# A change to a kernel

A Trainium2 kernel in Tile. Each change is traced through the code before it is run; then its result is given, and at the end why.

## The inputs

The reference program's inputs, by name, type and shape:

~~~text
x: float32 [4096, 256]
adj: float32 [4096, 4096]
L0_gnn_W: float32 [256, 256]
L0_gnn_b: float32 [256]
L0_gnn_a: float32 [8, 64]
L1_gnn_weight: float32 [256, 256]
L1_gnn_bias: float32 [256]
L2_gnn_W1: float32 [64, 256]
L2_gnn_W2: float32 [64, 64]
L2_gnn_W3: float32 [64, 256]
L2_gnn_U1: float32 [2, 256, 256]
L2_gnn_U2: float32 [2, 256, 256]
L2_gnn_ln_g: float32 [256]
L2_gnn_ln_b: float32 [256]
L3_gnn_W: float32 [512, 256]
L3_gnn_b: float32 [256]
~~~

## The kernel

This version passes the check below. Parts that the changes do not touch are left out, as marked.

~~~python
import math
from contextlib import ExitStack
import concourse.bass as bass
import concourse.tile as tile
from concourse import mybir
from concourse._compat import with_exitstack
# ... lines 7 to 12 stand in the diff
AX = mybir.AxisListType
PSUM = bass.MemoryType.PSUM
DRAM = bass.MemoryType.DRAM
P = 128
EPS = 1e-5
TOP_P = 0.9
BIG = 2.0 ** 100
LOG_LIFT = 0.6418538861723947
LEAST_BITS = 0x38000000
FREE_BITS = 27
QUANTILE = (0.000390757, -0.00995808, 0.0915907, -0.0693084, -4.75469)
# ... lines 24 to 26 left out
def row_broadcast(v, n):
    return bass.AP(tensor=v.tensor, offset=v.offset, ap=[[0, P], [1, n]])
class Net:
    def __init__(self, ctx, tc, args, out):
        self.ctx, self.tc, self.nc, self.out = ctx, tc, tc.nc, out
        self.__dict__.update(args)
        self.N, self.D = self.x.shape
        self.NB = self.N // P
        assert self.D == 256 and self.N % 1024 == 0 and self.N <= 4096
        self.rows = lambda a: a.rearrange("(b p) d -> p b d", p=P)
    def constants(self):
        nc = self.nc
        pool = self.ctx.enter_context(self.tc.tile_pool(name="const", bufs=1))
        self.ident = pool.tile([P, P], F32, name="ident")
        make_identity(nc, self.ident)
        self.eps = pool.tile([P, 1], F32, name="eps")
        nc.vector.memset(self.eps, EPS)
        self.deg = pool.tile([P, self.NB], F32, name="deg")
        self.X = pool.tile([P, self.NB, self.D], F32, name="X")
    def layernorm(self, pool, dst, src, gain=None, bias=None):
        nc = self.nc
        n = src.shape[1]
        stats = pool.tile([P, n, nc.vector.BN_STATS_DIM], F32, name="ln_stats")
        mv = pool.tile([P, n, nc.vector.BN_AGGR_DIM], F32, name="ln_mv")
        rstd = pool.tile([P, n], F32, name="ln_rstd")
        for q in range(n):
            nc.vector.bn_stats(stats[:, q, :], src[:, q, :])
            nc.vector.bn_aggr(mv[:, q, :], stats[:, q, :])
        std = pool.tile([P, n], F32, name="ln_std")
        nc.scalar.activation(std, mv[:, :, 1], AF.Sqrt, bias=self.eps)
        nc.vector.reciprocal(rstd, std)
        for q in range(n):
            nc.vector.tensor_scalar(dst[:, q, :], src[:, q, :], mv[:, q, 0:1], rstd[:, q:q + 1],
                                    op0=ALU.subtract, op1=ALU.mult)
            if gain is not None:
                nc.vector.tensor_mul(dst[:, q, :], dst[:, q, :], gain)
                nc.vector.tensor_add(dst[:, q, :], dst[:, q, :], bias)
    def transposed(self, psum, pool, src, name, bufs=2, out=None):
        nc = self.nc
        n = src.shape[1]
        if out is None:
            out = pool.tile([P, 2, n * P], F32, name=name, bufs=bufs)
        for c in range(2):
            ps = psum.tile([P, 512], F32, name="ps_tp")
            for q in range(n):
                nc.tensor.transpose(ps[:, q * P:(q + 1) * P], src[:, q, c * P:(c + 1) * P], self.ident)
            nc.scalar.copy(out[:, c, :], ps[:, :n * P])
        return out
    def load_w(self, pool, w, name):
        t = pool.tile([P, w.shape[0] // P, w.shape[1]], F32, name=name)
        self.nc.scalar.dma_start(t, w.rearrange("(c p) m -> p c m", p=P))
        return t
    def load_row(self, pool, v, name):
        n = v.shape[0]
# ... lines 81 to 94 stand in the diff
        C1 = C + 1
        IT = 512
        Q = IT // P
        G = min(8, NB)
        with ExitStack() as ctx:
            pool = ctx.enter_context(tc.tile_pool(name="l0", bufs=1))
            work = ctx.enter_context(tc.tile_pool(name="l0w", bufs=2))
            nfa = pool.tile([P, NB, H, C1], F32, name="nfa")
            lp = pool.tile([P, NB, H], F32, name="lp")
            lc = pool.tile([P, NB, H], F32, name="lc")
            lc02 = pool.tile([P, NB, H], F32, name="lc02")
            xr = self.rows(self.x)
            for g in range(NB // 4):
                nc.sync.dma_start(X[:, 4 * g:4 * g + 4, :], xr[:, 4 * g:4 * g + 4, :])
            with ExitStack() as pre:
                wp = pre.enter_context(tc.tile_pool(name="l0pre", bufs=1))
                ps = pre.enter_context(tc.tile_pool(name="l0ps", bufs=2, space=PSUM))
                w0 = self.load_w(wp, self.w0t, "w0")
                b0 = self.load_row(wp, self.b0, "b0")
                a_bc = wp.tile([P, 2, H, C], F32, name="a_bc")
                for s in range(2):
                    nc.scalar.dma_start(
                        a_bc[:, s],
                        bass.AP(tensor=self.a0.tensor, offset=self.a0.offset + s * C,
                                ap=[[0, P], [2 * C, H], [1, C]]))
                nc.vector.memset(nfa[:, :, :, C:C1].rearrange("p b h c -> p b (h c)"), 1.0)
                for g in range(NB // 4):
                    xT = self.transposed(ps, wp, X[:, 4 * g:4 * g + 4, :], "xT")
                    for q in range(4):
                        b = 4 * g + q
                        pn = ps.tile([P, 512], F32, name="ps_nf")
                        for c in range(2):
                            nc.tensor.matmul(pn[:, :D], xT[:, c, q * P:(q + 1) * P], w0[:, c, :],
                                             start=(c == 0), stop=(c == 1))
                        nf = nfa[:, b, :, 0:C]
                        nc.vector.tensor_add(nf, pn[:, :D].rearrange("p (h c) -> p h c", h=H),
                                             b0.rearrange("p (h c) -> p h c", h=H))
                        for s, dst in ((0, lp), (1, lc)):
                            prod = wp.tile([P, H, C], F32, name="prod", bufs=2)
                            nc.vector.tensor_mul(prod, nf, a_bc[:, s])
                            nc.vector.tensor_reduce(dst[:, b, :], prod, AX.X, ALU.add)
                nc.vector.tensor_scalar_mul(lc02.rearrange("p b h -> p (b h)"),
                                            lc.rearrange("p b h -> p (b h)"), 0.2)
            penp = ctx.enter_context(tc.tile_pool(name="l0pen", bufs=6))
            ep = ctx.enter_context(tc.tile_pool(name="l0e", bufs=2))
            ps_bc = ctx.enter_context(tc.tile_pool(name="l0bc", bufs=2, space=PSUM))
            ps_o = ctx.enter_context(tc.tile_pool(name="l0o", bufs=2, space=PSUM))
            ps_t = ctx.enter_context(tc.tile_pool(name="l0t", bufs=1, space=PSUM))
            ps_z = ctx.enter_context(tc.tile_pool(name="l0z", bufs=1, space=PSUM))
            for it in range(self.N // IT):
                i0 = it * Q
                pens = []
                for g in range(NB // G):
                    t = penp.tile([P, G, IT], F32, name="pen")
                    for q in range(Q):
                        nc.sync.dma_start(t[:, :, q * P:(q + 1) * P],
                                          self.adjt[i0 + q, :, g * G:(g + 1) * G, :])
                    flat = t.rearrange("p g i -> p (g i)")
                    nc.vector.tensor_scalar(flat, flat, 0.0, -BIG, op0=ALU.is_equal, op1=ALU.mult)
                    pens.append(t)
                zs = work.tile([P, Q, H, C1], F32, name="zs", bufs=1)
                for q in range(Q):
                    pz = ps_z.tile([P, 512], F32, name="pz")
                    for jc in range(NB):
                        nc.tensor.matmul(pz[:, :H * C1], pens[jc // G][:, jc % G, q * P:(q + 1) * P],
# ... lines 160 to 165 stand in the diff
                def largest(h):
                    acc = work.tile([P, IT], F32, name="acc")
                    for jc in range(NB):
                        pen = pens[jc // G][:, jc % G, :]
                        if jc == 0:
                            nc.vector.tensor_scalar_add(acc, pen, lc[:, jc, h:h + 1])
                        else:
                            nc.vector.scalar_tensor_tensor(acc, pen, lc[:, jc, h:h + 1], acc,
                                                           op0=ALU.add, op1=ALU.max)
                    pt = ps_t.tile([P, 512], F32, name="pt")
                    for q in range(Q):
                        nc.tensor.transpose(pt[:, q * P:(q + 1) * P], acc[:, q * P:(q + 1) * P], self.ident)
                    m = work.tile([P, Q], F32, name="m")
                    nc.vector.tensor_reduce(m, pt.rearrange("p (q k) -> p q k", q=Q), AX.X, ALU.max)
                    lph = lp[:, i0:i0 + Q, h]
                    nc.vector.tensor_add(m, m, lph)
                    nc.vector.scalar_tensor_tensor(m, m, 0.2, m, op0=ALU.mult, op1=ALU.max)
                    nc.vector.tensor_max(m, m, hz)
                    parts = work.tile([P, 2, Q], F32, name="parts")
                    nc.vector.tensor_sub(parts[:, 0, :], lph, m)
                    nc.vector.scalar_tensor_tensor(parts[:, 1, :], lph, 0.2, m, op0=ALU.mult, op1=ALU.subtract)
                    e0 = work.tile([P, Q], F32, name="e0", bufs=3)
                    nc.vector.tensor_scalar(e0, m, -1.0, 0.0, op0=ALU.mult, op1=ALU.min)
                    nc.scalar.activation(e0, e0, AF.Exp)
                    bc = ps_bc.tile([P, 2, IT], F32, name="bc")
                    for s in range(2):
                        for q in range(Q):
                            nc.tensor.matmul(bc[:, s, q * P:(q + 1) * P],
                                             parts[:, s, q:q + 1].to_broadcast([P, P]), self.ident,
                                             start=True, stop=True)
                    return bc, e0
                def attend(h, bc, e0):
                    po = ps_o.tile([C1, IT], F32, name="po")
                    for g in range(NB // 2):
                        e1 = ep.tile([P, 2, IT], F32, name="e1", bufs=3)
                        e2 = ep.tile([P, 2, IT], F32, name="e2", bufs=2)
                        for k in range(2):
                            jc = 2 * g + k
                            nc.scalar.activation(e2[:, k, :], bc[:, 1, :], AF.Identity, bias=lc02[:, jc, h:h + 1])
                            nc.vector.scalar_tensor_tensor(e1[:, k, :], bc[:, 0, :], lc[:, jc, h:h + 1], e2[:, k, :],
                                                           op0=ALU.add, op1=ALU.max)
                        jc = 2 * g
                        pen = pens[jc // G][:, jc % G:jc % G + 2, :]
                        nc.vector.tensor_tensor(e1, e1, pen, ALU.min)
                        nc.scalar.activation(e1, e1, AF.Exp)
                        for k in range(2):
                            jc = 2 * g + k
                            nc.tensor.matmul(po, nfa[:, jc, h, :], e1[:, k, :],
                                             start=(jc == 0), stop=(jc == NB - 1))
                    oT = work.tile([C1, IT], F32, name="oT")
                    nc.scalar.copy(oT, po)
                    pt = ps_t.tile([P, 512], F32, name="pt")
                    for q in range(Q):
                        nc.tensor.transpose(pt[:, q * C1:(q + 1) * C1], oT[:, q * P:(q + 1) * P],
                                            self.ident[:C1, :C1])
                    o = work.tile([P, Q, C1], F32, name="o")
                    nc.vector.tensor_mul(o, zs[:, :, h, :], e0.unsqueeze(2).to_broadcast([P, Q, C1]))
                    nc.vector.tensor_add(o, o, pt[:, :Q * C1].rearrange("p (q c) -> p q c", q=Q))
                    r = work.tile([P, Q], F32, name="r")
                    nc.vector.reciprocal(r, o[:, :, C])
                    nc.vector.tensor_mul(y[:, :, h * C:(h + 1) * C], o[:, :, :C],
                                         r.unsqueeze(2).to_broadcast([P, Q, C]))
# ... lines 228 to 231 left out
                xs = X[:, i0:i0 + Q, :]
                nc.vector.tensor_add(xs, xs, y)
                self.layernorm(work, xs, xs)
    def layer1(self):
        nc, tc, NB, D, X = self.nc, self.tc, self.NB, self.D, self.X
        with ExitStack() as ctx:
            pool = ctx.enter_context(tc.tile_pool(name="l1", bufs=1))
            work = ctx.enter_context(tc.tile_pool(name="l1w", bufs=2))
            psum = ctx.enter_context(tc.tile_pool(name="l1ps", bufs=2, space=PSUM))
            w1 = self.load_w(pool, self.w1, "w1")
            bias = self.load_row(pool, self.b1, "bias1")
            diag = pool.tile([P, NB], F32, name="diag")
            with nc.allow_non_contiguous_dma(reason="the diagonal"):
                nc.scalar.dma_start(
# ... lines 246 to 253 stand in the diff
                    ps = psum.tile([P, 512], F32, name="ps_sup")
# ... lines 255 to 274 stand in the diff
        A = 64
        HALF = N // 2
        with ExitStack() as ctx:
            pool = ctx.enter_context(tc.tile_pool(name="l2", bufs=1))
            work = ctx.enter_context(tc.tile_pool(name="l2w", bufs=2))
            psum = ctx.enter_context(tc.tile_pool(name="l2ps", bufs=2, space=PSUM))
            ps1 = ctx.enter_context(tc.tile_pool(name="l2ps1", bufs=1, space=PSUM))
            dram = ctx.enter_context(tc.tile_pool(name="l2d", bufs=1, space=DRAM))
            w1 = self.load_w(pool, self.aw1t, "aw1")
            w3 = pool.tile([P, 2, 2, A], F32, name="aw3")
            w2 = pool.tile([A, 2, A], F32, name="aw2")
# ... lines 286 to 294 stand in the diff
            nc.vector.tensor_scalar_add(rdeg, self.deg, 1.0)
            nc.vector.reciprocal(rdeg, rdeg)
            start = pool.tile([P, 2], I32, name="start")
            nc.vector.memset(start[:, 0:1], LEAST_BITS)
            nc.vector.memset(start[:, 1:2], LEAST_BITS | 1 << (FREE_BITS - 1))
# ... lines 300 to 307 stand in the diff
                nc.vector.memset(cs[:, i:i + 1], v)
            spread = pool.tile([P, NB], F32, name="spread")
            hvar = pool.tile([P, NB], F32, name="hvar")
            qsp = pool.tile([P, NB], F32, name="qsp")
            lnr = pool.tile([P, NB], F32, name="lnr")
            Zs = pool.tile([P, NB], F32, name="Zs")
            above = pool.tile([P, NB], F32, name="above")
            cuts = pool.tile([P, NB], F32, name="cuts")
            hids = pool.tile([P, NB], F32, name="hids")
            ties = pool.tile([P, NB], F32, name="ties")
            M = N // 256
# ... lines 319 to 326 stand in the diff
                ws = work.tile([P, 4096], F32, name="e", bufs=3)
# ... lines 328 to 339 stand in the diff
                    self.transposed(psum, work, src[:, 4 * g:4 * g + 4, :], None, out=xT)
                    pk = psum.tile([P, 512], F32, name="ps_tp")
                    for c in range(2):
# ... lines 343 to 360 stand in the diff
                    nc.sync.dma_start(qd[:, g * 512:(g + 1) * 512], qs[:, g * 512:(g + 1) * 512])
# ... lines 362 to 380 stand in the diff
                nc.scalar.activation(lnr, lnr, AF.Identity, scale=0.5, bias=cs[:, 0:1])
# ... lines 382 to 392 stand in the diff
                    pl = psum.tile([P, 2, 512], F32, name="ps_logit", bufs=2)
                    for s in range(2):
                        nc.tensor.matmul(pl[:, s, :], q[s * A:(s + 1) * A, :],
                                         kT[s * A:(s + 1) * A, c * 512:(c + 1) * 512], start=True, stop=True)
                    to = e2[:, :, c * 512:(c + 1) * 512]
                    if exp:
                        nc.scalar.activation(to, pl, AF.Exp, accum_out=exp["sums"][:, c:c + 1])
                    else:
                        nc.scalar.copy(to, pl)
            def small(name, n=1, bufs=2):
                return work.tile([P, n], F32, name=name, bufs=bufs)
            def fma(out, x, scale, bias, func=AF.Identity):
                nc.scalar.activation(out, x, func, scale=scale, bias=bias)
                return out
            def scores(b, above):
                q = work.tile([P, P], F32, name="q", bufs=2)
                nc.sync.dma_start(q, qd[:, b * P:(b + 1) * P])
                e = work.tile([P, N], F32, name="e", bufs=3)
                zp = small("zp", HALF // 512)
                product(q, e, sums=zp)
                Z = Zs[:, b:b + 1]
                nc.vector.tensor_reduce(Z, zp, AX.X, ALU.add)
                t = small("t")
# ... lines 416 to 433 stand in the diff
                far = small("far", bufs=3)
                few = small("few")
                fma(few, ri, above, cs[:, 6:7], AF.Relu)
                fma(few, few, 1e9, cs[:, 9:10])
                fma(far, ri, above, cs[:, 10:11], AF.Square)
                fma(far, far, 1.0, few)
                fs = small("fs", 4)
                for s in range(2):
                    for i, f in ((0, AF.Relu), (2, AF.Sign)):
                        ja = work.tile([P, HALF], BF16, name="ja", bufs=1)
                        nc.scalar.activation(ja, e[:, s * HALF:(s + 1) * HALF], f, bias=nc1,
                                             accum_out=fs[:, i + s:i + s + 1])
                S1 = small("S1", bufs=3)
                n1 = small("n1")
                fma(n1, fs[:, 2:3], 0.5, cs[:, 7:8])
                fma(n1, fs[:, 3:4], 0.5, n1)
                fma(S1, n1, c1, fs[:, 0:1])
                fma(S1, S1, 1.0, fs[:, 1:2])
                c2 = small("c2", bufs=3)
                fma(c2, c1, 1.0, w)
                fma(c2, S1, ri, c2)
                g1 = small("g1", bufs=3)
                fma(g1, Z, -TOP_P, S1)
                return e, b, c1, c2, S1, g1, ri, w, far
            def nucleus(e, b, c1, c2, S1, g1, ri, w, far, evals):
                Z = Zs[:, b:b + 1]
                thr = small("thr")
                nc.scalar.mul(thr, Z, TOP_P)
                def evaluate(name, c):
                    S = small(name)
                    junk = work.tile([P, N], BF16, name="v", bufs=1)
                    nc.vector.scalar_tensor_tensor(junk, e, c, e, op0=ALU.is_ge, op1=ALU.mult, accum_out=S)
                    return S
                def refined(k, S0, g0, c, ri):
                    ic, gw, sq = small(f"ic{k}"), small(f"gw{k}"), small(f"sq{k}")
                    nc.vector.reciprocal(ic, c)
                    nc.scalar.mul(gw, g0, ic)
                    nc.scalar.activation(sq, gw, AF.Square)
                    fma(sq, sq, 1.0, cs[:, 11:12])
                    nc.scalar.mul(sq, sq, ri)
                    def now(S):
                        d, to = small(f"d{k}"), small(f"ri{k}")
                        nc.vector.scalar_tensor_tensor(d, S, S0, ic, op0=ALU.subtract, op1=ALU.mult)
                        nc.vector.tensor_scalar(d, d, gw, -1.0, op0=ALU.mult, op1=ALU.mult)
# ... lines 478 to 482 left out
                c = small("c3")
                nc.vector.scalar_tensor_tensor(c, c1, 0.3, c2, op0=ALU.mult, op1=ALU.max)
                low = small("low")
                nc.scalar.mul(low, c, 0.3)
                hi = small("hi")
                if evals == 1:
                    c_w = small("c_w")
                    fma(c_w, c, 1.0, w)
                    S = evaluate("S2", c)
                    nc.vector.scalar_tensor_tensor(hi, S, ri, c_w, op0=ALU.mult, op1=ALU.add)
                    nc.vector.tensor_scalar(hi, hi, low, far, op0=ALU.max, op1=ALU.mult)
                else:
                    now = refined(2, S1, g1, c, ri)
                    S2 = evaluate("S2", c)
                    ri = now(S2)
# ... lines 498 to 503 left out
                    ri = now(S3)
# ... lines 505 to 509 left out
                for s in range(2):
                    v = work.tile([P, HALF], F32, name="v", bufs=1)
                    ec = e[:, s * HALF:(s + 1) * HALF]
                    nc.vector.scalar_tensor_tensor(v, ec, hi, ec, op0=ALU.is_lt, op1=ALU.mult,
                                                   accum_out=sb[:, s:s + 1])
# ... lines 515 to 561 left out
            def settled():
# ... lines 563 to 579 left out
                pt = psum.tile([P, 512], F32, name="ps_tp")
# ... lines 581 to 583 left out
                pt = psum.tile([P, 512], F32, name="ps_tp")
                nc.tensor.transpose(pt[:1, :NB], each, self.ident[:NB, :NB])
                row = work.tile([1, NB + 1], I32, name="row", bufs=1)
# ... lines 587 to 589 left out
            def exact_scores(b):
                q = work.tile([P, P], F32, name="q", bufs=2)
                nc.sync.dma_start(q, qd[:, bass.ds(b * P, P)])
                e = work.tile([P, N], F32, name="e", bufs=3)
                product(q, e)
                nb = work.tile([P, 1], F32, name="nb")
                nc.vector.tensor_reduce(nb, e, AX.X, ALU.max)
                nc.vector.tensor_scalar(nb, nb, -1.0, LOG_LIFT, op0=ALU.mult, op1=ALU.add)
                Z = work.tile([P, 1], F32, name="Z")
                nc.scalar.activation(e, e, AF.Exp, bias=nb, accum_out=Z)
                return e, Z
            def exact_nucleus(e, Z):
                CH = 1024
                thr = work.tile([P, 1], F32, name="thr")
                nc.vector.tensor_scalar_mul(thr, Z, TOP_P)
                junk = work.tile([P, N], BF16, name="v", bufs=1)
                t, cand = start[:, 0:1], start[:, 1:2]
                for bit in range(FREE_BITS - 1, -1, -1):
                    S = work.tile([P, 1], F32, name="S")
                    nc.vector.scalar_tensor_tensor(junk, e, cand.bitcast(F32), e, op0=ALU.is_ge, op1=ALU.mult,
                                                   accum_out=S)
# ... lines 611 to 619 left out
                S = work.tile([P, 1], F32, name="S")
                nc.vector.scalar_tensor_tensor(junk, e, tf, e, op0=ALU.is_gt, op1=ALU.mult, accum_out=S)
# ... lines 622 to 626 left out
                sums = work.tile([P, N // CH], F32, name="sums")
                before = -1.0
                for c in range(N // CH):
                    ec = e[:, c * CH:(c + 1) * CH]
                    two = work.tile([P, 2, CH], F32, name="v", bufs=1)
                    eq, cnt = two[:, 0, :], two[:, 1, :]
                    nc.vector.tensor_scalar(eq, ec, tf, None, op0=ALU.is_equal)
                    nc.vector.tensor_tensor_scan(cnt, ones.to_broadcast([P, CH]), eq, before, op0=ALU.mult, op1=ALU.add)
                    last = work.tile([P, 1], F32, name="last")
                    nc.vector.tensor_copy(last, cnt[:, CH - 1:CH])
                    before = last
                    nc.vector.scalar_tensor_tensor(eq, cnt, lim[:, 0:1], eq, op0=ALU.is_ge, op1=ALU.mult)
                    nc.vector.scalar_tensor_tensor(ec, ec, tf, ec, op0=ALU.is_ge, op1=ALU.mult)
                    nc.vector.scalar_tensor_tensor(ec, eq, lim[:, 1:2], ec, op0=ALU.mult, op1=ALU.add,
                                                   accum_out=sums[:, c:c + 1])
                r = work.tile([P, 1], F32, name="r")
                nc.vector.tensor_reduce(r, sums, AX.X, ALU.add)
# ... lines 644 to 650 stand in the diff
                    for k in range(4):
                        jc = 4 * g + k
                        nc.tensor.transpose(pt[:, k * P:(k + 1) * P], e[:, jc * P:(jc + 1) * P], self.ident)
                    aT = work.tile([P, 512], F32, name="aT", bufs=2)
# ... lines 655 to 684 stand in the diff
                    if b + 2 < NB:
                        stage[b + 2] = scores(b + 2, ABOVE[step])
                    if b + 1 < NB:
                        rs[b + 1] = nucleus(*stage[b + 1], evals=1 + step)
# ... lines 689 to 719 stand in the diff
            pool = ctx.enter_context(tc.tile_pool(name="l3", bufs=1))
            work = ctx.enter_context(tc.tile_pool(name="l3w", bufs=2))
            psum = ctx.enter_context(tc.tile_pool(name="l3ps", bufs=2, space=PSUM))
            w = self.load_w(pool, self.w3, "w3")
            bias = self.load_row(pool, self.b3, "bias3")
            rdeg = pool.tile([P, NB], F32, name="rdeg3")
            nc.vector.tensor_scalar_max(rdeg, self.deg, 1.0)
            nc.vector.reciprocal(rdeg, rdeg)
# ... lines 728 to 736 stand in the diff
                for k, t in enumerate((xT, aT)):
                    for c in range(2):
                        nc.tensor.matmul(ph[:, :D], t[:, c, :], w[:, 2 * k + c, :],
                                         start=(k == 0 and c == 0), stop=(k == 1 and c == 1))
                h = work.tile([P, 1, D], F32, name="h")
                nc.vector.tensor_add(h[:, 0], ph[:, :D], bias)
                nc.vector.scalar_tensor_tensor(h[:, 0], h[:, 0], 0.0, X[:, b, :], op0=ALU.max, op1=ALU.add)
                y = work.tile([P, 1, D], F32, name="y")
                self.layernorm(work, y, h)
                nc.scalar.dma_start(out[:, b, :], y[:, 0])
@with_exitstack
# ... lines 748 to 754 stand in the diff
def kernel(**inputs):
    import numpy as np
    import concourse.bacc as bacc
    from concourse.bass_utils import run_bass_kernel_spmd
    get = {k: np.asarray(v) for k, v in inputs.items()}
    n, d = get["x"].shape
    nb = n // P
    laid = {
        "x": get["x"],
        "adjt": get["adj"].reshape(nb, P, nb, P).transpose(0, 3, 2, 1),
# ... lines 765 to 772 left out
        "u1t": get["L2_gnn_U1"].transpose(0, 2, 1),
        "u2t": get["L2_gnn_U2"].transpose(0, 2, 1),
        "ln_g": get["L2_gnn_ln_g"],
        "ln_b": get["L2_gnn_ln_b"],
        "w3": get["L3_gnn_W"],
# ... lines 778 to 790 left out
~~~

## The check

Each version is built for the chip and then run in the instruction-level simulator with its race detector on. The run must end, and the outputs must be finite and agree with the reference within bounds. A version can fail by a data race, a semaphore race, a deadlock, NaN or inf, wrong values, a read of memory that it has not written, or a refusal by the build. The simulator fills memory that was never written with NaN and refuses most reads of bytes that still belong to an earlier tile. Tile gives a tile its slot at its first write; tiles of one tag take their slots in the order in which the code first writes them, while other ready work may be reordered; a deadlock over slots is found when the kernel is built. The race detector takes semaphore waits and drains, with what follows from them, as order. Queue order serves between TensorE's matmuls and transposes, except in the row-tile case below; on another engine it does not order a compute instruction's write after an earlier compute instruction's read, whatever the distance. It also counts as data races, when nothing orders them, two engines on one PSUM bank and 32-partition quadrant, reads included; two matmuls from different row tiles of one tiling mode into one bank and quadrant; and two Pool instructions in which different Q7 cores both read or both write the same 16 partitions, the cores being counted from each operand's start partition. A wait on an engine's compute instruction covers its earlier compute instructions. Most reads of SBUF or PSUM bytes last written under another tensor's name are refused, padding included.

## Change 1, to the kernel above

~~~diff
--- before.py
+++ after.py
@@ -7,6 +7,7 @@
 from concourse.masks import make_identity
 F32 = mybir.dt.float32
 I32 = mybir.dt.int32
+F32R = mybir.dt.float32r
 BF16 = mybir.dt.bfloat16
 AF = mybir.ActivationFunctionType
 ALU = mybir.AluOpType
@@ -81,14 +82,26 @@
         t = pool.tile([P, n], F32, name=name)
         self.nc.scalar.dma_start(t, row_broadcast(v, n))
         return t
+    def split(self, dst, src):
+        self.nc.scalar.copy(dst[:, 0, :], src)
+        self.nc.vector.tensor_sub(dst[:, 1, :], src, dst[:, 0, :].bitcast(F32))
+    def open_split(self):
+        pool = self.ctx.enter_context(self.tc.tile_pool(name="split", bufs=1))
+        self.XD = pool.tile([P, self.NB, 2, self.D], F32R, name="XD")
+    def adj_copy(self):
+        pool = self.ctx.enter_context(self.tc.tile_pool(name="adjs", bufs=1, space=DRAM))
+        self.adjs = pool.tile([self.NB, P, self.NB, P], F32, name="adjs")
+        for b in range(self.NB):
+            self.nc.gpsimd.dma_start(self.adjs[b], self.adjt[b])
     def adj_product(self, pool, ps, b, rhs, bufs=5, G=8):
         nc = self.nc
         for g in range(self.NB // G):
-            a = pool.tile([P, G, P], F32, name="adj_piece", bufs=bufs)
-            nc.sync.dma_start(a, self.adjt[bass.ds(b, 1), :, g * G:(g + 1) * G, :].rearrange("o p g i -> (o p) g i"))
+            a = pool.tile([P, G, P], F32R, name="adj_piece", bufs=bufs)
+            nc.sync.dma_start(a.bitcast(F32), self.adjs[bass.ds(b, 1), :, g * G:(g + 1) * G, :].rearrange("o p g i -> (o p) g i"))
             for k in range(G):
                 jc = g * G + k
-                nc.tensor.matmul(ps, a[:, k, :], rhs(jc), start=(jc == 0), stop=(jc == self.NB - 1))
+                nc.tensor.matmul(ps, a[:, k, :], rhs(jc).rearrange("p s d -> p (s d)"),
+                                 start=(jc == 0), stop=(jc == self.NB - 1))
     def layer0(self):
         nc, tc, NB, D, X = self.nc, self.tc, self.NB, self.D, self.X
         H, C = 8, 32
@@ -160,6 +173,8 @@
                                          nfa[:, jc].rearrange("p h c -> p (h c)"),
                                          start=(jc == 0), stop=(jc == NB - 1))
                     nc.scalar.mul(zs[:, q].rearrange("p h c -> p (h c)"), pz[:, :H * C1], -1.0 / BIG)
+                nc.vector.tensor_scalar(self.deg[:, i0:i0 + Q], zs[:, :, 0, C], -1.0, float(self.N),
+                                        op0=ALU.mult, op1=ALU.add)
                 hz = work.tile([P, Q], F32, name="hz")
                 nc.vector.tensor_scalar(hz, zs[:, :, 0, C], 0.0, -BIG, op0=ALU.is_equal, op1=ALU.mult)
                 y = work.tile([P, Q, D], F32, name="y", bufs=1)
@@ -246,8 +261,9 @@
                     diag,
                     bass.AP(tensor=self.adjt.tensor, offset=self.adjt.offset,
                             ap=[[NB * P + 1, P], [P * NB * P + P, NB]]))
-            sup = pool.tile([P, NB, D + 1], F32, name="sup")
-            nc.vector.memset(sup[:, :, D], 1.0)
+            dg = pool.tile([P, NB], F32R, name="dg")
+            nc.vector.tensor_copy(dg, diag)
+            XD = self.XD
             for g in range(NB // 4):
                 xT = self.transposed(psum, work, X[:, 4 * g:4 * g + 4, :], "xT")
                 for q in range(4):
@@ -255,20 +271,21 @@
                     for c in range(2):
                         nc.tensor.matmul(ps[:, :D], xT[:, c, q * P:(q + 1) * P], w1[:, c, :],
                                          start=(c == 0), stop=(c == 1))
-                    nc.vector.tensor_copy(sup[:, 4 * g + q, :D], ps[:, :D])
+                    self.split(XD[:, 4 * g + q], ps[:, :D])
             pd = psum.tile([P, 512], F32, name="ps_sup")
             for jc in range(NB):
-                nc.tensor.matmul(pd[:, :D], diag[:, jc:jc + 1].to_broadcast([P, P]), sup[:, jc, :D],
+                nc.tensor.matmul(pd, dg[:, jc:jc + 1].to_broadcast([P, P]), XD[:, jc].rearrange("p s d -> p (s d)"),
                                  start=(jc == 0), stop=(jc == NB - 1))
             row = pool.tile([P, D], F32, name="row1")
             nc.vector.tensor_add(row, pd[:, :D], bias)
+            nc.vector.tensor_add(row, row, pd[:, D:])
             for b in range(NB):
                 ps = psum.tile([P, 512], F32, name="ps_adj")
-                self.adj_product(work, ps[:, :D + 1], b, lambda jc: sup[:, jc, :])
-                nc.scalar.copy(self.deg[:, b:b + 1], ps[:, D:D + 1])
+                self.adj_product(work, ps, b, lambda jc: XD[:, jc])
                 xb = X[:, b:b + 1, :]
                 nc.gpsimd.tensor_add(xb[:, 0], xb[:, 0], row)
                 nc.vector.tensor_add(xb[:, 0], xb[:, 0], ps[:, :D])
+                nc.vector.tensor_add(xb[:, 0], xb[:, 0], ps[:, D:])
                 self.layernorm(work, xb, xb)
     def layer2(self):
         nc, tc, NB, D, X, N = self.nc, self.tc, self.NB, self.D, self.X, self.N
@@ -286,9 +303,7 @@
             for s in range(2):
                 nc.scalar.dma_start(w3[:, :, s, :], self.aw3t.rearrange("(c p) m -> p c m", p=P))
                 nc.scalar.dma_start(w2[:, s, :], self.aw2t)
-            us = []
-            for n in range(2):
-                us.append([self.load_w(pool, self.u1t[n], f"u1_{n}"), self.load_w(pool, self.u2t[n], f"u2_{n}")])
+            u = pool.tile([P, 2, 2, D], F32, name="u12")
             gain = self.load_row(pool, self.ln_g, "ln_g")
             lnb = self.load_row(pool, self.ln_b, "ln_b")
             rdeg = pool.tile([P, NB], F32, name="rdeg")
@@ -300,8 +315,6 @@
             ones = pool.tile([P, 1], F32, name="ones")
             nc.vector.memset(ones, 1.0)
             kT = pool.tile([P, HALF], F32, name="kT")
-            Xf1 = pool.tile([P, NB, D], F32, name="Xf1")
-            Xa1 = pool.tile([P, NB, D], F32, name="Xa1")
             consts = [math.log(math.sqrt(2 * math.pi) / N), *QUANTILE, -FEW, 0.5 * N, 14.0, 0.75, 0.5, 400.0]
             cs = pool.tile([P, len(consts)], F32, name="cs")
             for i, v in enumerate(consts):
@@ -319,8 +332,14 @@
             tin = pool.tile([P, NB, M], F32, name="tin")
             tto = pool.tile([P, NB, M], BF16, name="tto")
             qd = dram.tile([P, N], F32, name="qd")
-            xd = dram.tile([P, NB, D], F32, name="xd")
-            nc.scalar.dma_start(xd, X)
+            xd = dram.tile([NB, P, 2, D], F32, name="xd")
+            xad = dram.tile([NB, P, D], F32, name="xad")
+            xfd = dram.tile([NB, P, 2, D], F32, name="xfd")
+            xo = dram.tile([NB, P, D], F32, name="xo")
+            XD = self.XD
+            for b in range(NB):
+                self.split(XD[:, b], X[:, b, :])
+                nc.scalar.dma_start(xd[b, :, 0, :], X[:, b, :])
             def at(b):
                 return bass.ds(b, 1)
             def keys(src):
@@ -328,12 +347,13 @@
                 kr = ws[:, 0:NB * (A + 1)].rearrange("p (b m) -> p b m", m=A + 1)
                 o = NB * (A + 1)
                 q1 = ws[:A, o:o + 512]
-                mom = ws[:A, o + 512:o + 512 + A + 1]
-                prod = ws[:A, 0:512]
-                id2 = ws[:A, o + 1624:o + 1752].rearrange("p (s m) -> p s m", s=2)
+                mom = ws[:A, o + 512:o + 641]
+                id2 = ws[:A, o + 648:o + 776].rearrange("p (s m) -> p s m", s=2)
+                xT = ws[:, o + 776:o + 1800].rearrange("p (c m) -> p c m", c=2)
+                qg = work.tile([P, 4096], F32, name="e", bufs=3)
                 for s in range(2):
                     nc.vector.tensor_copy(id2[:, s, :], self.ident[:A, :A])
-                xT = ws[:, o + 600:o + 1624].rearrange("p (c m) -> p c m", c=2)
+                nc.vector.tensor_copy(mom[:, :A], self.ident[:A, :A])
                 nc.vector.memset(kr[:, :, A:A + 1], 1.0)
                 qs = work.tile([P, N], F32, name="e", bufs=3)
                 for g in range(NB // 4):
@@ -343,18 +363,18 @@
                         nc.tensor.matmul(pk, w3[:, c].rearrange("p s m -> p (s m)"), xT[:, c, :],
                                          start=(c == 0), stop=(c == 1))
                     s, where = divmod(g * 512, HALF)
-                    nc.vector.tensor_copy(kT[s * A:(s + 1) * A, where:where + 512], pk[s * A:(s + 1) * A, :])
-                    pr = psum.tile([P, 512], F32, name="ps_tp")
-                    for q in range(4):
-                        for c in range(2):
-                            nc.tensor.matmul(pr[:, q * A:(q + 1) * A], xT[:, c, q * P:(q + 1) * P], w3[:, c, 0, :],
-                                             start=(c == 0), stop=(c == 1))
-                    nc.vector.tensor_copy(kr[:, 4 * g:4 * g + 4, :A],
-                                          pr[:, :4 * A].rearrange("p (q m) -> p q m", q=4))
+                    half = slice(s * A, (s + 1) * A)
+                    nc.vector.tensor_copy(kT[half, where:where + 512], pk[half, :])
                     pq = psum.tile([P, 512], F32, name="ps_tp")
                     for c in range(2):
                         nc.tensor.matmul(pq[:A], w1[:, c, :], xT[:, c, :], start=(c == 0), stop=(c == 1))
                     nc.scalar.copy(q1, pq[:A])
+                    pr = psum.tile([P, 512], F32, name="ps_tp")
+                    for q in range(4):
+                        nc.tensor.transpose(pr[:, q * A:(q + 1) * A], kT[half, where + q * P:where + (q + 1) * P],
+                                            self.ident[half, half])
+                    nc.vector.tensor_copy(kr[:, 4 * g:4 * g + 4, :A],
+                                          pr[:, :4 * A].rearrange("p (q m) -> p q m", q=4))
                     pq = psum.tile([P, 512], F32, name="ps_tp")
                     nc.tensor.matmul(pq, w2.rearrange("p s m -> p (s m)"), q1, start=True, stop=True)
                     nc.scalar.copy(qs[:, g * 512:(g + 1) * 512], pq)
@@ -362,19 +382,18 @@
                 pm = ps1.tile([P, 512], F32, name="ps_a")
                 for b in range(NB):
                     nc.tensor.matmul(pm[:A, :A + 1], kr[:, b, :A], kr[:, b, :], start=(b == 0), stop=(b == NB - 1))
-                nc.vector.tensor_scalar_mul(mom, pm[:A, :A + 1], 1.0 / N)
-                pst = ps1.tile([P, 512], F32, name="ps_r")
-                for g in range(NB // 4):
+                nc.vector.tensor_scalar_mul(mom[:, A:], pm[:A, :A + 1], 1.0 / N)
+                mean = work.tile([P, NB], F32, name="mean", bufs=1)
+                for b in range(NB):
                     pg = psum.tile([P, 512], F32, name="ps_tp")
-                    nc.tensor.matmul(pg[:A], mom[:, :A], qs[:A, g * 512:(g + 1) * 512], start=True, stop=True)
-                    nc.vector.tensor_mul(prod, pg[:A], qs[:A, g * 512:(g + 1) * 512])
-                    for q in range(4):
-                        b = 4 * g + q
-                        nc.tensor.matmul(pst[:, b:b + 1], prod[:, q * P:(q + 1) * P], ones[:A], start=True, stop=True)
-                        nc.tensor.matmul(pst[:, NB + b:NB + b + 1], qs[:A, b * P:(b + 1) * P], mom[:, A:A + 1],
-                                         start=True, stop=True)
-                nc.scalar.activation(hvar, pst[:, NB:2 * NB], AF.Square)
-                nc.vector.tensor_sub(hvar, pst[:, 0:NB], hvar)
+                    nc.tensor.matmul(pg[:, :2 * A + 1], qs[:A, b * P:(b + 1) * P], mom, start=True, stop=True)
+                    g = qg[:, b % 8 * 256:b % 8 * 256 + 2 * A + 1]
+                    nc.scalar.copy(g, pg[:, :2 * A + 1])
+                    nc.vector.tensor_copy(mean[:, b:b + 1], g[:, 2 * A:])
+                    nc.vector.scalar_tensor_tensor(g[:, :A], g[:, :A], 1.0, g[:, A:2 * A], op0=ALU.mult, op1=ALU.mult,
+                                                   accum_out=hvar[:, b:b + 1])
+                nc.vector.tensor_mul(mean, mean, mean)
+                nc.vector.tensor_sub(hvar, hvar, mean)
                 nc.vector.tensor_scalar_max(hvar, hvar, 1e-6)
                 nc.scalar.activation(lnr, hvar, AF.Ln)
                 nc.scalar.activation(spread, lnr, AF.Exp, scale=0.5)
@@ -382,11 +401,10 @@
                 nc.vector.tensor_scalar(hvar, hvar, 0.5, -0.7, op0=ALU.mult, op1=ALU.add)
                 nc.vector.tensor_scalar_add(qsp, spread, QUANTILE[-1])
                 pc = psum.tile([P, 512], F32, name="ps_tp")
-                nc.tensor.matmul(pc[:, 0:1], id2.rearrange("p s m -> p (s m)"), mom[:, A:A + 1],
-                                 start=True, stop=True)
-                mean = work.tile([P, 1], F32, name="mean")
-                nc.vector.tensor_copy(mean, pc[:, 0:1])
-                nc.vector.tensor_scalar(kT, kT, mean, None, op0=ALU.subtract)
+                nc.tensor.matmul(pc[:, 0:1], id2.rearrange("p s m -> p (s m)"), mom[:, 2 * A:], start=True, stop=True)
+                off = work.tile([P, 1], F32, name="off")
+                nc.vector.tensor_copy(off, pc[:, 0:1])
+                nc.vector.tensor_scalar(kT, kT, off, None, op0=ALU.subtract)
             def product(q, out, **exp):
                 e2 = out.rearrange("p (s n) -> p s n", s=2)
                 for c in range(HALF // 512):
@@ -416,18 +434,18 @@
                 nc.scalar.activation(t, Z, AF.Ln, scale=(1 - TOP_P) / N)
                 fma(t, t, -1.0, hvar[:, b:b + 1], AF.Relu)
                 fma(t, t, -1.0, cs[:, 8:9], AF.Relu)
-                u = small("u")
-                fma(u, t, QUANTILE[0], cs[:, 2:3])
+                z = small("z")
+                fma(z, t, QUANTILE[0], cs[:, 2:3])
                 for k in (3, 4):
-                    fma(u, u, t, cs[:, k:k + 1])
-                fma(u, u, t, qsp[:, b:b + 1])
+                    fma(z, z, t, cs[:, k:k + 1])
+                fma(z, z, t, qsp[:, b:b + 1])
                 c1 = small("c1", bufs=3)
-                nc.scalar.activation(c1, u, AF.Exp, scale=spread[:, b:b + 1])
+                nc.scalar.activation(c1, z, AF.Exp, scale=spread[:, b:b + 1])
                 nc1 = small("nc1")
                 nc.scalar.mul(nc1, c1, -1.0)
                 ri = small("ri", bufs=3)
-                nc.scalar.activation(u, u, AF.Square)
-                fma(ri, u, 0.5, lnr[:, b:b + 1], AF.Exp)
+                nc.scalar.activation(z, z, AF.Square)
+                fma(ri, z, 0.5, lnr[:, b:b + 1], AF.Exp)
                 w = small("w", bufs=3)
                 nc.scalar.mul(w, Z, ri)
                 nc.scalar.mul(w, w, -TOP_P)
@@ -644,7 +662,7 @@
                 nc.vector.scalar_tensor_tensor(r, Z, 1e-12, r, op0=ALU.mult, op1=ALU.max)
                 nc.vector.reciprocal(r, r)
                 return r
-            def attention(dst, src, e, r):
+            def attention(dst, e, r):
                 pa = ps1.tile([P, 512], F32, name="ps_a")
                 for g in range(NB // 4):
                     pt = psum.tile([P, 512], F32, name="ps_tp")
@@ -655,30 +673,49 @@
                     nc.scalar.copy(aT, pt)
                     for k in range(4):
                         jc = 4 * g + k
-                        nc.tensor.matmul(pa[:, :D], aT[:, k * P:(k + 1) * P], src[:, jc, :],
+                        nc.tensor.matmul(pa[:, :D], aT[:, k * P:(k + 1) * P], X[:, jc, :],
                                          start=(jc == 0), stop=(jc == NB - 1))
                 nc.scalar.mul(dst, pa[:, :D], r)
-            def diffuse(dst, src, b):
+            def diffuse(dst, b):
                 pr = ps1.tile([P, 512], F32, name="ps_r")
-                self.adj_product(work, pr[:, :D], b, lambda jc: src[:, jc, :], bufs=5, G=4)
-                nc.vector.tensor_add(dst, pr[:, :D], src[:, at(b), :].rearrange("p b d -> p (b d)"))
+                self.adj_product(work, pr, b, lambda jc: XD[:, jc], bufs=5, G=4)
+                own = XD[:, at(b)].rearrange("p o s d -> p (o s) d").bitcast(F32)
+                nc.vector.tensor_add(dst, own[:, 0], own[:, 1])
+                nc.vector.tensor_add(dst, dst, pr[:, :D])
+                nc.vector.tensor_add(dst, dst, pr[:, D:])
                 nc.scalar.mul(dst, dst, rdeg[:, at(b)])
-            def finish(b, xb, f1, a1, two):
+            def terms(dst, src, two):
                 pz = ps1.tile([P, 512], F32, name="ps_r")
-                terms = [(f1, us[0][0]), (a1, us[0][1]), (two[:, 0:1, :], us[1][0]), (two[:, 1:2, :], us[1][1])]
-                for i, (x, u) in enumerate(terms):
-                    xT = self.transposed(psum, work, x, "xT")
+                for i in range(2):
+                    xT = self.transposed(psum, work, two[:, i:i + 1, :], "xT")
                     for c in range(2):
-                        nc.tensor.matmul(pz[:, :D], xT[:, c, :], u[:, c, :],
-                                         start=(i == 0 and c == 0), stop=(i == 3 and c == 1))
-                h = work.tile([P, 1, D], F32, name="h", bufs=1)
-                nc.vector.tensor_add(h[:, 0], xb[:, 0], pz[:, :D])
-                self.layernorm(work, h, h, gain, lnb)
-                nc.vector.tensor_add(h[:, 0], h[:, 0], xb[:, 0])
-                self.layernorm(work, X[:, at(b), :], h)
+                        nc.tensor.matmul(pz[:, :D], xT[:, c, :], u[:, i, c, :],
+                                         start=(i == 0 and c == 0), stop=(i == 1 and c == 1))
+                nc.vector.tensor_add(dst, src, pz[:, :D])
+            def close(step, b, two):
+                xb = work.tile([P, 2, D], F32, name="xb", bufs=1)
+                nc.scalar.dma_start(xb[:, :1 + step], xd[at(b), :, :1 + step].rearrange("o p s d -> (o p) s d"))
+                h = work.tile([P, 1, D], F32, name="h", bufs=2)
+                if step == 0:
+                    nc.scalar.dma_start(xad[at(b)].rearrange("o p d -> (o p) d"), two[:, 1, :])
+                    terms(h[:, 0], xb[:, 0], two)
+                    nc.scalar.dma_start(xd[at(b), :, 1, :].rearrange("o p d -> (o p) d"), h[:, 0])
+                else:
+                    terms(h[:, 0], xb[:, 1], two)
+                    self.layernorm(work, h, h, gain, lnb)
+                    nc.vector.tensor_add(h[:, 0], h[:, 0], xb[:, 0])
+                    self.layernorm(work, h, h)
+                    nc.scalar.dma_start(xo[at(b)].rearrange("o p d -> (o p) d"), h[:, 0])
             for step in range(2):
-                sf, sa = (X, X) if step == 0 else (Xf1, Xa1)
-                keys(sa)
+                if step == 1:
+                    for b in range(0, NB, 4):
+                        nc.sync.dma_start(X[:, b:b + 4, :], xad[b:b + 4].rearrange("b p d -> p b d"))
+                for i, ut in enumerate((self.u1t, self.u2t)):
+                    nc.scalar.dma_start(u[:, i], ut[step].rearrange("(c p) m -> p c m", p=P))
+                keys(X)
+                if step == 1:
+                    for b in range(0, NB, 4):
+                        nc.sync.dma_start(XD[:, b:b + 4].bitcast(F32), xfd[b:b + 4].rearrange("b p s d -> p b s d"))
                 stage = {0: scores(0, ABOVE[step])}
                 rs = {}
                 for b in range(-1, NB):
@@ -689,31 +726,28 @@
                     if b < 0:
                         continue
                     e = stage.pop(b)[0]
+                    two = work.tile([P, 2, D], F32, name="two", bufs=1)
+                    diffuse(two[:, 0, :], b)
                     if step == 0:
-                        diffuse(Xf1[:, b, :], sf, b)
-                        attention(Xa1[:, b, :], sa, e, rs.pop(b))
-                    else:
-                        two = work.tile([P, 2, D], F32, name="two", bufs=1)
-                        diffuse(two[:, 0, :], sf, b)
-                        attention(two[:, 1, :], sa, e, rs.pop(b))
-                        finish(b, X[:, b:b + 1, :], Xf1[:, b:b + 1, :], Xa1[:, b:b + 1, :], two)
+                        part = work.tile([P, 2, D], F32R, name="part", bufs=1)
+                        self.split(part, two[:, 0, :])
+                        nc.scalar.dma_start(xfd[b], part.bitcast(F32))
+                    attention(two[:, 1, :], e, rs.pop(b))
+                    close(step, b, two)
                 row = settled()
                 with tc.If(nc.values_load(row[:, NB:], min_val=0, max_val=1) == 0):
                     with tc.For_i(0, NB, 1) as b:
                         with tc.If(nc.values_load(row[:, at(b)], min_val=0, max_val=1) == 0):
                             e, Z = exact_scores(b)
                             r = exact_nucleus(e, Z)
-                            if step == 0:
-                                attention(Xa1[:, at(b), :].rearrange("p b d -> p (b d)"), sa, e, r)
-                            else:
-                                two = work.tile([P, 2, D], F32, name="two", bufs=1)
-                                diffuse(two[:, 0, :], sf, b)
-                                attention(two[:, 1, :], sa, e, r)
-                                xs = work.tile([P, 3, D], F32, name="v", bufs=1)
-                                nc.sync.dma_start(xs[:, 0:1, :], xd[:, at(b), :])
-                                nc.vector.tensor_copy(xs[:, 1:2, :], Xf1[:, at(b), :])
-                                nc.vector.tensor_copy(xs[:, 2:3, :], Xa1[:, at(b), :])
-                                finish(b, xs[:, 0:1, :], xs[:, 1:2, :], xs[:, 2:3, :], two)
+                            two = work.tile([P, 2, D], F32, name="two", bufs=1)
+                            diffuse(two[:, 0, :], b)
+                            attention(two[:, 1, :], e, r)
+                            close(step, b, two)
+            for b in range(0, NB, 4):
+                nc.sync.dma_start(X[:, b:b + 4, :], xo[b:b + 4].rearrange("b p d -> p b d"))
+                for k in range(4):
+                    self.split(XD[:, b + k], X[:, b + k, :])
     def layer3(self):
         nc, tc, NB, D, X = self.nc, self.tc, self.NB, self.D, self.X
         with ExitStack() as ctx:
@@ -728,9 +762,11 @@
             out = self.rows(self.out)
             for b in range(NB):
                 ps = psum.tile([P, 512], F32, name="ps_adj")
-                self.adj_product(work, ps[:, :D], b, lambda jc: X[:, jc, :])
+                self.adj_product(work, ps, b, lambda jc: self.XD[:, jc])
                 agg = work.tile([P, 1, D], F32, name="agg")
                 nc.scalar.mul(agg[:, 0], ps[:, :D], rdeg[:, b:b + 1])
+                nc.vector.scalar_tensor_tensor(agg[:, 0], ps[:, D:], rdeg[:, b:b + 1], agg[:, 0],
+                                               op0=ALU.mult, op1=ALU.add)
                 xT = self.transposed(psum, work, X[:, b:b + 1, :], "xT")
                 aT = self.transposed(psum, work, agg, "aT")
                 ph = psum.tile([P, 512], F32, name="ps_h")
@@ -748,7 +784,9 @@
 def tile_adj_resnorm(ctx: ExitStack, tc: tile.TileContext, args, out: bass.AP):
     net = Net(ctx, tc, args, out)
     net.constants()
+    net.adj_copy()
     net.layer0()
+    net.open_split()
     net.layer1()
     net.layer2()
     net.layer3()
~~~

### Trace

1. Hunks in order.
 - The F32R name is added.
 - `split`, `open_split` (`XD`, [P, NB, 2, 256] F32R), `adj_copy` (DRAM `adjs`) are new. `adj_product` reads `adjs` into F32R pieces, with rhs 512 columns wide.
 - Layer 0: `self.deg` comes from `zs`.
 - Layer 1: `sup` becomes `XD`, `dg` is F32R, and `pd` and `ps` fill a bank.
 - Layer 2 setup: `us` becomes `u`; `Xf1` and `Xa1` go; DRAM `xd` becomes [NB, P, 2, D]; DRAM `xad`, `xfd`, `xo` come.
 - `keys`: new scratch offsets, `qg` on tag "e", `kr` from transposes of `kT`, moments by one matmul per block.
 - `scores`: `u` renamed `z`.
 - `attention`, `diffuse`, `terms`, `close` and the step loop are rewritten.
 - Layer 3: adds the second half of `ps`. The driver opens the two pools.

2. `adj_copy`. Who writes `adjs` before it is read? `self.nc.gpsimd.dma_start(self.adjs[b], self.adjt[b])` runs over every b before layer 0. Both sides are [P, NB, P] F32, DRAM to DRAM, with no cast. Every block is filled, and the first read is in layer 1 through the tile, so Tile puts the semaphore there.

3. F32R operands. Would the load into `a` be a cast? The Trainium skill's DMA page says a float32r destination always casts and that casts belong to GpSimd; `a.bitcast(F32)` makes both sides F32, so the sync queue may carry it. `xfd` and the XD reload are bitcast likewise. XD and `dg` are otherwise written by Scalar and Vector instructions with F32R output. Whether the builder demands a rounding producer for `a`, the Trainium skill does not say; this stays a residual risk. The matmul pairs F32R with F32R in all three uses: `a` with XD, `dg` with XD, and layer 3's XD.

4. Bank size: `rhs(jc).rearrange("p s d -> p (s d)")` is 2 × 256 = 512 columns, one 2 KiB bank. `ps`, `pd`, `pr` are [P, 512]. start is at jc = 0, stop at NB - 1, and no other group is open in that bank.

5. `split` with PSUM source in layer 1: can Scalar and Vector read one bank together? The subtraction reads `dst[:, 0, :].bitcast(F32)`, which the Scalar copy writes, so it waits for the copy. It takes one PSUM input and one SBUF input, both starting at partition 0. Layer 3 is the same shape: `agg` from `nc.scalar.mul` feeds the added `scalar_tensor_tensor`.

6. deg. `pz` column C of head 0 sums pen times 1.0, giving -BIG times the zeros; times -1/BIG gives the zero count, exact in powers of two and small integers. -count + N equals the old sum for a 0/1 adjacency. it = 0 writes deg[:, 0:4]; with NB = 32 the last writes deg[:, 28:32]. All columns are written before `rdeg`.

7. `keys` offsets at NB = 32: o = 2080. q1 is 2080..2592, mom 2592..2721 (129 columns), id2 2728..2856, xT 2856..3880, below 4096. Nothing overlaps.

8. Transposes of `kT`. g = 0 of N = 4096 has s = 0, half 0:64, where 0; g = 4 has s = 1, half 64:128, where 0; g = 7 has where 1536, up to 2048. Input is [64, 128], output [128, 64] at pr[:, q*64], identity `self.ident[half, half]`, starting at the same partition as the input. Do row tiles 0 and 64 meet in one bank unordered? All four q of one g share a row tile. The next user of that ps_tp slot starts after the Vector copy that read all of `pr`, and that copy waits on the transposes. No pair from different row tiles is left unordered.

9. Moments. K = 64: qs[:64, block] against mom gives q, Mq and the mean product, columns 0..64, 64..128, 128. mom[:, :A] holds the identity, mom[:, A:] is scaled from `pm`; both precede. `g` is 129 wide at b%8*256: b = 0 at 0, b = 7 at 1792, b = 8 back at 0, ordered by Tile as WAR. The sum of q·Mq minus mean squared equals the old hvar. `pc` uses mom[:, 128:129], the mean.

10. Could tag "e", three slots, lock? First writes: ws, then qs in the loop, then qg after `pm`. In step 0 all three are free. In step 1 the earlier e tiles are already popped and read out. scores(0) first writes its e only after `pc`, since its matmuls read the `kT` rewritten after `pc`; nothing in `keys` waits for scores. The cycle is not there.

11. Names: `u` is now the weight tile read in `terms`; `scores` uses z throughout its printed lines. In layer 2, `g` in `keys` is local.

12. Step 0 data. X stays the input: attention and keys read X, nothing in the loop writes it. XD is its split. `xd[b, :, 0]` keeps x. `close(0)` stores a1 to xad and x plus the first two terms to `xd[..., 1, :]`; `part` stores f1 to xfd. Every b runs from 0 to NB - 1, so every DRAM row is written. xb loads only `:1 + step` planes, so plane 1 is not read in step 0.

13. Step 1 data. X is reloaded from xad and XD from xfd, after `keys(X)` and before the first `diffuse`. u is reloaded with ut[1]. `close(1)` adds the last two terms to xd plane 1, normalises, adds xb[:, 0], normalises and stores xo. That is the old `finish` in two parts. At the end X comes from xo and XD is its split, which layer 3 reads.

14. Fallback. A second `close(0, b)` rewrites xad and plane 1 from plane 0, so a repeat is idempotent; xfd needs no change as f1 does not depend on the nucleus. In step 1 planes 0 and 1 are not overwritten, so the repeat is safe there too. `xd[at(b), :, 1, :]` has o step P*2*D and p step 2*D with 128 rows, so the merge (o p) is regular.

15. Slots two, part, xb with bufs=1: two(b+1) waits for the transposes and the xad store of two(b), all emitted earlier. ps_r passes pr(b), pz(b), pr(b+1); each is read by Vector work that needs no later tile. Banks: ps_tp 2, ps_logit 4, ps_a, ps_r: 8, as before.

16. Space in layer 2 at N = 4096, in bytes: const 33440, XD 65536, pool about 20864, e 49152, v 8192, ja 4096, adj_piece 10240, xT 2048, aT 4096, two, part, xb and h 8192, q 1024, mean, off and row about 350: about 207200. Some eighty to a hundred small slots at 32 each add about 3000, near 210500 for the printed lines against about 212,800. Is this growth? XD equals the removed Xf1 and Xa1 (2 × 32768); us 8192 becomes u 4096; part 2048, xb 2048 and h 1024 more, mean about 128: +1152. Tiles in lines left out are unknown, so the total cannot be closed.

17. Weighing. No data race, unwritten read, slot cycle or wrong index was found in printed lines. Remaining risks are the build: first, SBUF room at the largest N, then a producer check on F32R pieces. The riskiest new access is the XD reload against step 0's matmuls, closed by its lying in the tile XD, whose readers Tile tracks, at `nc.sync.dma_start(XD[:, b:b + 4].bitcast(F32), ...)`. The forecast is a pass, with a build refusal as the likeliest failure.

Verdict before the run: it passes the check (chance of passing: 75 in 100).

### Result

The version passed the check. It also gave the right result on a Trainium2 chip.

## Why change 1 passed

A near version produced NaN or inf:

~~~text
NonfiniteError: xd_18988 has 32768 nan elements, 50%
~~~

From that version to this one:

~~~diff
--- before.py
+++ after.py
@@ -695,5 +695,5 @@
             def close(step, b, two):
                 xb = work.tile([P, 2, D], F32, name="xb", bufs=1)
-                nc.scalar.dma_start(xb, xd[at(b)].rearrange("o p s d -> (o p) s d"))
+                nc.scalar.dma_start(xb[:, :1 + step], xd[at(b), :, :1 + step].rearrange("o p s d -> (o p) s d"))
                 h = work.tile([P, 1, D], F32, name="h", bufs=2)
                 if step == 0:
@@ -736,7 +736,7 @@
                     close(step, b, two)
                 row = settled()
-                with tc.If(nc.values_load(row[:, NB:], min_val=0, max_val=1) < 2):
+                with tc.If(nc.values_load(row[:, NB:], min_val=0, max_val=1) == 0):
                     with tc.For_i(0, NB, 1) as b:
-                        with tc.If(nc.values_load(row[:, at(b)], min_val=0, max_val=1) < 2):
+                        with tc.If(nc.values_load(row[:, at(b)], min_val=0, max_val=1) == 0):
                             e, Z = exact_scores(b)
                             r = exact_nucleus(e, Z)
~~~

The change makes `xd` a two-plane DRAM tile, `xd = dram.tile([NB, P, 2, D], F32, name="xd")`. Before the loop only plane 0 is written, by `nc.scalar.dma_start(xd[b, :, 0, :], X[:, b, :])`. Plane 1 of a block is first written late in `close` at step 0, after that call has already loaded `xb`. The load is safe because it takes `xd[at(b), :, :1 + step]`: one plane at step 0, both at step 1, when every plane 1 has been stored.

The near version loaded `xd[at(b)]` whole. A block holds 128 × 2 × 256 = 65536 elements; plane 1 is 128 × 256 = 32768, exactly the message's "32768 nan elements, 50%". The message names `xd_18988` but no instruction; the first main-loop call at step 0, block 0, is the likely reader.

The other differing lines, `< 2` against `== 0`, open the fallback for every block. It runs after the main loop has stored every plane 1 of that step, so it likely did not cause the NaN. No run separates the two edits.

The deciding rule is the stated check: memory never written holds NaN. Which plane is unwritten follows from the code.

The trace in hindsight. Step 12 decided it: `xb` loads only `:1 + step` planes, so plane 1 is not read at step 0; the near version's message confirms that. Step 14 also holds: a repeated `close` at step 0 reads plane 0 and rewrites plane 1, and at step 1 it writes neither.

Step 13 is false in "X is reloaded from xad and XD from xfd, after `keys(X)`": the load of X from `xad` stands before `keys(X)`, and only the XD reload follows it.

Recounted and right: mom 2592 to 2721, xT ending at 3880, eight banks, pool 20864 bytes, growth +1152. Step 16 could not close its total because lines are left out, and step 3 left the F32R producer check open. The pass settles both for the build as run. Step 17 chose the XD reload as riskiest; the near failure was at `xd`.

To carry over. When a DRAM scratch tile gains a plane that is written only later in the same pass, check that each earlier load slices to the planes already stored, on the first pass as well as on the last.
